# A change to a kernel

A Trainium2 kernel in raw Bass. Each change is traced through the code before it is run; then its result is given, and at the end why.

## The inputs

The reference program's inputs, by name, type and shape:

~~~text
x: float32 [64, 128, 512]
ctx_2048: float32 [64, 128, 512]
L0_attn_Wq: float32 [512, 512]
L0_attn_bq: float32 [512]
L0_attn_Wk: float32 [512, 512]
L0_attn_bk: float32 [512]
L0_attn_Wv: float32 [512, 512]
L0_attn_bv: float32 [512]
L0_attn_Wo: float32 [512, 512]
L0_attn_bo: float32 [512]
L0_xattn_Wi: float32 [1536, 16]
L0_xattn_bi: float32 [16]
L0_xattn_Wf: float32 [1536, 16]
L0_xattn_bf: float32 [16]
L0_xattn_ln_scale: float32 [512]
L0_ffn_select_weight: float32 [8, 512, 8]
L0_ffn_select_mean_diff: float32 [8, 512]
L0_ffn_imp_center: float32 [8]
L0_ffn_imp_slope: float32 [8]
L0_ffn_lora_update: float32 [8, 512, 8]
L0_ffn_lora_degen: float32 [8, 512, 8]
L0_ffn_bias_w: float32 [8, 512]
L0_ffn_debias_w: float32 [8, 512]
~~~

## The kernel

This version passes the check below. Parts that the changes do not touch are left out, as marked.

~~~python
from collections import namedtuple
from contextlib import ExitStack
import concourse.bass as bass
from concourse import mybir
ALU = mybir.AluOpType
ACT = mybir.ActivationFunctionType
AX_X = mybir.AxisListType.X
F32 = mybir.dt.float32
F32R = mybir.dt.float32r
BF16 = mybir.dt.bfloat16
P = 128
NT = 64
E = 512
CH = E // P
H = 16
D = E // H
HD = D + 1
G = 16
GW = 32 + H
NX = 8
NR = 8
NW = 2 * NX * NR + NX
NL = NX * NR + NX
LN_EPS = 1e-5
ML_EPS = 1e-6
LAGS = 6
PADS = 7
PEEL = 10
class Tile:
    def __init__(self, k, regs=None, dma=None, u=None):
        self.k, self.regs, self.dma, self.u = k, regs, dma, u
    def older(self, n):
        return Tile(self.k - n, self.regs, self.dma, self.u)
    def parity(self):
        return self.k % 2
    def real(self):
        return self.regs is not None or 0 <= self.k < NT
    def index(self):
        return self.k if self.u is None else self.u * 2 + self.k
def upto(tile, back=0):
    if tile.regs is None:
        return min(max(tile.k + 1 - back, 0), NT)
    return tile.regs[tile.k + 1 - back]
def upto_quarter(tile, j):
    if tile.regs is None:
        return 4 * tile.k + j + 1
    return tile.regs[("quarter", 4 * tile.k + j + 1)]
def landed(tile, pieces):
    if tile.dma is None:
        return 16 * pieces * (tile.k // 2 + 1)
    return tile.dma[(pieces, tile.k // 2 + 1)]
def stored(tile):
    return 16 * tile.k if tile.dma is None else tile.dma[("out", tile.k)]
def bass_decoder(nc, x, ctx, wq, wk, wv, wo, bqkv, bo, rope, ident, mask_l, mask_r, head_rows,
                 w_gate, b_gate, ln_scale, w_expert, debias, degen, expert_rows, out):
    with ExitStack() as stack:
        def sb(name, shape, dt=F32):
            return stack.enter_context(nc.sbuf_tensor(name, shape, dt))
        def sem(name):
            return stack.enter_context(nc.semaphore(name))
# ... lines 61 to 79 left out
        degen_sb = sb("degen_sb", [NL, E])
# ... lines 81 to 87 left out
        QT = sb("QT", [P, E])
        KT = sb("KT", [P, E])
        VT = sb("VT", [P, E])
        VG = sb("VG", [P, CH, P])
        neg_max = sb("neg_max", [P, 4, 4])
        ex = sb("ex", [P, 4, 4, 32])
        PT = sb("PT", [P, 4, 4, 32])
# ... lines 95 to 116 left out
        FM = sb("FM", [H, P])
# ... lines 118 to 121 left out
        m_dram = nc.dram_tensor("m_rows", (2, H, P), F32, kind="Internal").ap()
# ... lines 123 to 135 left out
        rs2 = sb("rs2", [P, 1])
        x2 = [sb(f"x2_{i}", [P, E]) for i in range(2)]
        rs2sq = sb("rs2sq", [P, 1])
        x2sq = [sb(f"x2sq{i}", [P, 1]) for i in range(2)]
# ... lines 140 to 146 left out
        f_s = sb("f_s", [P, NX])
        f_u = sb("f_u", [P, NX])
        f_v = sb("f_v", [P, NX])
        f_e = sb("f_e", [P, NX])
        f_e1 = sb("f_e1", [P, NX])
        gate = sb("gate", [P, NX])
        g_max = sb("g_max", [P, 1])
        g_key = sb("g_key", [P, NX])
        g_kmax = sb("g_kmax", [P, 1])
        g_rest = [sb(f"g_rest{i}", [P, 1]) for i in range(2)]
        L = sb("L", [P, NL])
        LT = sb("LT", [NL, P])
        y3 = [sb(f"y3_{i}", [P, E]) for i in range(2)]
        st3 = sb("st3", [P, 6])
        mv3 = sb("mv3", [P, 2])
        ve3 = sb("ve3", [P, 1])
        rs3 = sb("rs3", [P, 1])
        yo = sb("yo", [P, E])
        quad = stack.enter_context(nc.psum_tensor("quad", [P, 4, 512], F32))
        bank = {i: stack.enter_context(nc.psum_tensor(f"bank{i}", [P, 512], F32)) for i in range(4, 8)}
        once = """const_in w_in bias_step prod_set shift_ps scale_set
            shift_set pads_set high_set low_set center_set""".split()
        each = """xT_ps xhigh_sb xlow_sb q_ps k_ps v_ps QT_sb KT_sb VT_sb VG_ps VG_sb xres_sb
            S_ps max_sb sub_sb ex_sb sum_sb rec_sb exn_sb PT_sb
            O_ps Ohigh_sb Olow_sb proj_ps r1_sb st1_sb mv1_sb ve1_sb rs1_sb x1_sb
            x1T_ps x1T_sb cT_ps cT_sb c1_ps c1_sb gate_ps gs_sb gabs_sb gexp_sb gln_sb logf_sb
            Fs_sb a_sb M_sb FM_sb aT_ps acol_sb QK_ps H_ps Hs_sb sq_sb
            hn0_sb hn1_sb hn2_sb hnn_sb hvar_sb hve_sb hrs_sb y1_sb y2_sb r2_sb
            st2_sb mv2_sb ve2_sb rs2_sb x2_sb rs2sq_sb
            x2T_ps x2T_sb F_ps fz_sb fz2_sb fn1_sb fn2_sb fn3_sb fs_sb fu_sb fv_sb fe_sb fe1_sb
            gate_sb gmax_sb gkey_sb gkmax_sb oh_sb L_sb LT_ps LT_sb Y_ps y3_sb st3_sb mv3_sb
            ve3_sb rs3_sb yo_sb""".split()
        four = "Dx_sb Dm_sb C_sb".split()
        two = "x_in c_in r_in mb_in".split()
        semaphores = {n: sem(n) for n in once + each + ["y_out", "m_out"]}
        semaphores |= {n: [sem(f"{n}{j}") for j in range(4)] for n in four}
        semaphores |= {n: [sem(f"{n}{j}") for j in range(2)] for n in two}
        s = namedtuple("Semaphores", semaphores)(**semaphores)
        w_in = [[Dx[0][:, i].rearrange("p c n -> p (c n)") for i in range(CH)],
                [Dx[1][:, i].rearrange("p c n -> p (c n)") for i in range(CH)],
                [Mb[0][:, 4 * c:4 * c + 4, :].rearrange("p g n -> p (g n)") for c in range(CH)],
                [Mb[1][:, 4 * c:4 * c + 4, :].rearrange("p g n -> p (g n)") for c in range(CH)]]
        bias_in = [t[0:1, :] for t in (y3[0], y3[1], yo)]
        bias_rest = [t[0:1, :] for t in (x1[0], x1[1], x2[0])]
        consts = [
            *[(bias_in[n], bqkv[:, n * E:(n + 1) * E]) for n in range(3)], (bo_sb[:], bo.broadcast_to([P, E])), (id_sb[:], ident),
            (wg_sb[:], w_gate.rearrange("(m c p) n -> p m c n", p=P, c=CH)), (bg_sb[:], b_gate),
            (lns_sb[:], ln_scale.broadcast_to([P, E])), (wx_sb[:], w_expert.rearrange("(c p) n -> p c n", p=P)),
            (debias_sb[:], debias.rearrange("(c p) n -> p c n", p=P)), (degen_sb[:], degen),
            (xrow_sb[:], expert_rows.unsqueeze(0).broadcast_to([P, 3, NX])),
        ]
        CONST_IN = 16 * len(consts)
        def flat(t):
            return t[:].rearrange("p w v n -> p (w v n)")
        def chunks(t):
            return t[:].rearrange("p c n -> p (c n)")
        def edge(eng, t, *pairs):
            if t.regs is None:
                for semaphore, back in pairs:
                    eng.wait_ge(semaphore, upto(t, back))
        def steps(eng, step, stop=NT):
            for k in range(PEEL):
                step(Tile(k))
            with eng.Fori(PEEL // 2, stop // 2) as u:
                regs = {k: eng.snap(u * 2 + k) for k in range(-LAGS - 2, 3)}
                dma = {(n, k): eng.snap(u * (16 * n) + 16 * n * k) for n in (1, 4) for k in range(-1, 2)}
                dma |= {("out", k): eng.snap(u * 32 + 16 * k) for k in range(-LAGS, 2)}
                for k in range(2):
                    step(Tile(k, regs, dma, u))
            for k in range(stop, NT + LAGS):
                step(Tile(k))
# ... lines 218 to 220 left out
        def _(sp):
            for dst, src in consts:
                sp.dma_start(dst, src).then_inc(s.const_in, 16)
            def load_x(t):
                for w in range(4):
                    rows = xb[t.parity()][32 * w:32 * w + 32, :]
                    sp.dma_start(rows, x_v[t.index(), w]).then_inc(
                        s.x_in[t.parity()], 16)
            def load_res(t):
                sp.dma_start(xr[t.parity()][:], x[t.index()]).then_inc(s.r_in[t.parity()], 16)
            def load_ctx(t):
                sp.dma_start(cb[t.parity()][:], ctx[t.index()]).then_inc(s.c_in[t.parity()], 16)
            def store(t):
                sp.wait_ge(s.yo_sb, upto(t))
                sp.dma_start(out[t.index()], yo[:]).then_inc(s.y_out, 16)
            def spread_M(t):
                sp.wait_ge(s.M_sb, upto(t))
                edge(sp, t, (s.Dx_sb[3], 2))
                sp.dma_start(m_dram[t.parity()], M_row[:]).then_inc(s.m_out, 16)
                sp.wait_ge(s.m_out, stored(t.older(-1)))
                sp.dma_start(Mb[t.parity()][:], m_dram[t.parity()].unsqueeze(0).broadcast_to([P, H, P])).then_inc(
                    s.mb_in[t.parity()], 16)
# ... lines 243 to 249 left out
            def step(a):
# ... lines 251 to 254 left out
                if n1.real():
                    sp.wait_ge(s.cT_ps, upto(n1, 2))
                    load_ctx(n1)
                    sp.wait_ge(s.r1_sb, upto(n1, 2))
                    load_res(n1)
                if f.real():
# ... lines 261 to 266 left out
        def _(pe):
            mm = nc.tensor.matmul
            def transposes(dst, src):
                for c in range(CH):
                    last = nc.tensor.transpose(dst[:, c * P:(c + 1) * P], src[:, c * P:(c + 1) * P], id_sb[:])
                return last
            def bias(b, n):
                mm(bank[b][:], ones_bf[:], bias3[:, n * E:(n + 1) * E], start=True, stop=False)
            def high_part(b, high, n, lo, hi):
                for c in range(lo, hi):
                    mm(bank[b][:], high[:, c, :], w_high[n][:, c, :], start=False, stop=False)
                    mm(bank[b][:], high[:, c, :], w_low[n][:, c, :], start=False, stop=False)
            def low_part(b, low, n):
                for c in range(CH):
                    last = mm(bank[b][:], low[:, c, :], w_high[n][:, c, :], start=False, stop=c == CH - 1)
                return last
            def product(b, high, low, n, first):
                for c in range(CH):
                    mm(bank[b][:], high[:, c, :], w_high[n][:, c, :], start=first and c == 0, stop=False)
                    mm(bank[b][:], high[:, c, :], w_low[n][:, c, :], start=False, stop=False)
                for c in range(CH):
                    last = mm(bank[b][:], low[:, c, :], w_high[n][:, c, :], start=False, stop=c == CH - 1)
                return last
            def p_xT(t):
                pe.wait_ge(s.x_in[t.parity()], landed(t, 4))
                edge(pe, t, (s.cT_sb, 1), (s.r1_sb, 2), (s.x1T_sb, 2))
                transposes(bank[5], xb[t.parity()]).then_inc(s.xT_ps, 1)
            def p_q(t):
                if t.k == 0 and t.regs is None:
                    pe.wait_ge(s.low_set, 4)
                pe.wait_ge(s.xlow_sb, upto(t))
                edge(pe, t, (s.xhigh_sb, 0), (s.VT_sb, 1), (s.VG_sb, 1), (s.fn1_sb, 5))
                bias(4, 0)
                product(4, x_high, x_low, 0, False).then_inc(s.q_ps, 1)
            def p_k(t):
                pe.wait_ge(s.x2T_sb, upto(t, 4))
                edge(pe, t, (s.xhigh_sb, 0), (s.xlow_sb, 0), (s.Hs_sb, 3), (s.acol_sb, 2), (s.y3_sb, 6), (s.LT_sb, 6))
                bias(6, 1)
                product(6, x_high, x_low, 1, False).then_inc(s.k_ps, 1)
            def p_v(t):
                edge(pe, t, (s.xhigh_sb, 0), (s.xlow_sb, 0), (s.VG_sb, 1), (s.QT_sb, 0), (s.fn1_sb, 4))
                bias(4, 2)
                high_part(4, x_high, 2, 0, 2)
            def p_v_rest(t):
                high_part(4, x_high, 2, 2, CH)
                low_part(4, x_low, 2).then_inc(s.v_ps, 1)
            def p_VG(t):
                pe.wait_ge(s.VT_sb, upto(t))
                edge(pe, t, (s.QT_sb, 0), (s.fn1_sb, 4))
                transposes(bank[4], VT).then_inc(s.VG_ps, 1)
            def a_S(t):
                for j in range(4):
                    pe.wait_ge(s.C_sb[j], upto(t, 2))
                edge(pe, t, (s.QT_sb, 0), (s.KT_sb, 0), (s.Ohigh_sb, 1), (s.Olow_sb, 1))
                for w in range(4):
                    mm(quad[:, w, 0:P], pair_l[:], pair_r[:], start=True, stop=True, skip_group_check=True)
                for v in range(4):
                    for c in range(4):
                        cols = slice(v * P + 32 * c, v * P + 32 * c + 32)
                        for w in range(4):
                            rows = slice(32 * w, 32 * w + 32)
                            last = mm(quad[32 * c:32 * c + 32, w, 32 * v:32 * v + 32], QT[rows, cols], KT[rows, cols],
                                      start=False, stop=True, skip_group_check=True, tile_position=(32 * w, 32 * c))
                last.then_inc(s.S_ps, 1)
            def a_O(t):
                pe.wait_ge(s.pads_set, PADS)
                pe.wait_ge(s.PT_sb, upto(t))
                pe.wait_ge(s.VG_sb, upto(t))
                edge(pe, t, (s.sub_sb, 0), *[(s.C_sb[j], 2) for j in range(4)])
                for v in range(4):
                    for w in range(4):
                        for c in range(4):
                            rows = slice(32 * c, 32 * c + 32)
                            last = mm(quad[32 * w:32 * w + 32, c, 32 * v:32 * v + 32], VG[rows, v, 32 * w:32 * w + 32],
                                      PT[rows, w, v, :], start=True, stop=True, skip_group_check=True,
                                      tile_position=(32 * c, 32 * w))
                last.then_inc(s.O_ps, 1)
            def a_proj(t):
                pe.wait_ge(s.Olow_sb, upto(t))
                edge(pe, t, (s.Ohigh_sb, 0), (s.cT_sb, 0), (s.xlow_sb, -1), (s.x1T_sb, 1))
                high = O_high[:].rearrange("p (c n) -> p c n", n=P)
                low = O_low[:].rearrange("p (c n) -> p c n", n=P)
                product(5, high, low, 3, True).then_inc(s.proj_ps, 1)
            def m_cT(t):
                pe.wait_ge(s.c_in[t.parity()], landed(t, 1))
                edge(pe, t, (s.xlow_sb, 0), (s.r1_sb, 1), (s.x1T_sb, 1))
                transposes(bank[5], cb[t.parity()]).then_inc(s.cT_ps, 1)
            def m_c1(t):
                edge(pe, t, (s.cT_sb, 0), (s.gs_sb, 0), (s.Hs_sb, 1))
                for c in range(CH):
                    last = mm(bank[7][:, c * P:(c + 1) * P], cT[t.parity()][:, c, :], center[:], start=True, stop=True)
                last.then_inc(s.c1_ps, 1)
            def m_x1T(t):
                pe.wait_ge(s.x1_sb, upto(t))
                edge(pe, t, (s.cT_sb, 0), (s.xlow_sb, -1), (s.r1_sb, 0))
                transposes(bank[5], x1[t.parity()]).then_inc(s.x1T_ps, 1)
            def m_gate(t):
                pe.wait_ge(s.x1T_sb, upto(t))
                edge(pe, t, (s.cT_sb, 0), (s.c1_sb, 1), (s.Hs_sb, 2))
                for n in range(CH):
                    mm(bank[7][0:GW, 0:P], wg_sb[:, 0, n, :], x1T[t.parity()][:, n, :], start=(n == 0), stop=False)
                for n in range(CH):
                    last = mm(bank[7][0:GW, 0:P], wg_ctx[:, n, :], cT[t.parity()][:, n, :], start=False,
                              stop=(n == CH - 1))
                last.then_inc(s.gate_ps, 1)
            def m_aT(t):
                pe.wait_ge(s.pads_set, PADS)
                pe.wait_ge(s.FM_sb, upto(t))
                pe.wait_ge(s.Hs_sb, upto(t, 1))
                edge(pe, t, (s.y3_sb, 5), (s.x2T_sb, 3), (s.KT_sb, -1), (s.LT_sb, 4))
                nc.tensor.transpose(bank[6][:, 0:H], a_row[:], id_sb[0:H, 0:H])
                nc.tensor.transpose(bank[6][:, H:2 * H], FM[:], id_sb[0:H, 0:H]).then_inc(s.aT_ps, 1)
            def m_QK(t):
                for j in range(3):
                    pe.wait_ge(s.Dm_sb[j], upto(t))
                edge(pe, t, (s.x1T_sb, 0), (s.cT_sb, 0), (s.sub_sb, -1), (s.Ohigh_sb, -1), (s.Olow_sb, -1))
                for n in range(CH):
                    for j in range(4):
                        rows = slice(32 * j, 32 * j + 32)
                        last = mm(quad[:, j, n * P:(n + 1) * P], cT[t.parity()][rows, n, :], x1T[t.parity()][rows, n, :],
                                  start=True, stop=True)
                last.then_inc(s.QK_ps, 1)
            def m_H(t):
                pe.wait_ge(s.LT_sb, upto(t, 3))
                for j in range(4):
                    pe.wait_ge(s.C_sb[j], upto(t))
                edge(pe, t, (s.c1_sb, 0), (s.acol_sb, 0), (s.y3_sb, 4), (s.x2T_sb, 2), (s.KT_sb, -2), (s.gs_sb, -1))
            def heads(t, lo, hi):
                for h in range(lo, hi):
                    last = mm(bank[6 + h // 8][:, (h % 8) * HD:(h % 8 + 1) * HD], Dx[t.parity()][:, h % 4, h // 4, :],
                              c1[:, h, :], start=True, stop=True)
                return last
            def x_x2T(t):
                pe.wait_ge(s.x2_sb, upto(t))
                edge(pe, t, (s.Hs_sb, -1), (s.acol_sb, -2), (s.y3_sb, 2), (s.KT_sb, -3), (s.LT_sb, 2))
                transposes(bank[6], x2[t.parity()]).then_inc(s.x2T_ps, 1)
            def x_F(t):
                pe.wait_ge(s.x2T_sb, upto(t))
                pe.wait_ge(s.QT_sb, upto(t, -4))
                edge(pe, t, (s.VT_sb, -3), (s.VG_sb, -3))
                for c in range(CH):
                    last = mm(bank[4][:, 0:NW], x2T[:, c, :], wx_sb[:, c, :], start=(c == 0), stop=(c == CH - 1))
                last.then_inc(s.F_ps, 1)
            def x_LT(t):
                pe.wait_ge(s.L_sb, upto(t))
                pe.wait_ge(s.KT_sb, upto(t, -5))
                edge(pe, t, (s.Hs_sb, -2), (s.acol_sb, -3), (s.y3_sb, 1), (s.x2T_sb, -1))
                nc.tensor.transpose(bank[6][0:NL, 0:P], L[:], id_sb[:]).then_inc(s.LT_ps, 1)
            def x_Y(t):
                pe.wait_ge(s.acol_sb, upto(t, -4))
                edge(pe, t, (s.LT_sb, 0), (s.Hs_sb, -3), (s.x2T_sb, -1), (s.KT_sb, -5))
                mm(bank[6][:], LT[:], degen_sb[:], start=True, stop=True).then_inc(s.Y_ps, 1)
            pe.wait_ge(s.const_in, CONST_IN)
            pe.wait_ge(s.prod_set, 3)
            pe.wait_ge(s.pads_set, PADS)
            for c in range(CH):
                last = mm(bank[4][:, 0:NW], ones_f[:], wx_prod[:, c, :], start=(c == 0), stop=(c == CH - 1))
            last.then_inc(s.shift_ps, 1)
            pe.wait_ge(s.shift_set, 1)
            pe.wait_ge(s.bias_step, 15)
            pe.wait_ge(s.center_set, 11)
            def step(a):
                b, c, d, e, f, g = [a.older(n) for n in range(1, 7)]
                if c.real():
# ... lines 431 to 436 left out
                if b.real():
                    p_v(b)
                if d.real():
                    heads(d, 5, H).then_inc(s.H_ps, 1)
                if b.real():
                    p_v_rest(b)
                    m_cT(b)
                if c.real():
                    m_aT(c)
                    m_c1(c)
                if b.real():
                    p_VG(b)
                if g.real():
                    x_Y(g)
                if a.real():
                    p_xT(a)
                if b.real():
                    a_O(b)
                if e.real():
                    x_x2T(e)
                if a.real():
                    p_q(a)
                if b.real():
                    a_proj(b)
                if a.real():
                    p_k(a)
                if c.real():
                    m_QK(c)
# ... lines 465 to 472 left out
        def _(act):
            go = nc.scalar.activation
            def p_xT(t):
                act.wait_ge(s.xT_ps, upto(t))
                edge(act, t, (s.q_ps, 1), (s.k_ps, 1), (s.v_ps, 1))
                go(chunks(x_high), bank[5][:], ACT.Copy).then_inc(s.xhigh_sb, 1)
            def p_VG(t):
                act.wait_ge(s.VG_ps, upto(t))
                edge(act, t, (s.O_ps, 1))
                go(chunks(VG), bank[4][:], ACT.Copy).then_inc(s.VG_sb, 1)
            def a_exp(t):
                act.wait_ge(s.sub_sb, upto(t))
                edge(act, t, (s.sum_sb, 1), (s.PT_sb, 1))
                go(flat(ex), flat(ex), ACT.Exp).then_inc(s.ex_sb, 1)
            def a_O(t):
                act.wait_ge(s.O_ps, upto(t))
                edge(act, t, (s.proj_ps, 1))
                go(O_high[:].rearrange("p (g c n) -> p c g n", c=4, n=2),
                   quad[:, :, 0:P].rearrange("p c (g n) -> p c g n", n=2), ACT.Copy).then_inc(s.Ohigh_sb, 1)
            def m_cT(t):
                act.wait_ge(s.cT_ps, upto(t))
                edge(act, t, (s.c1_ps, 2), (s.gate_ps, 2), (s.QK_ps, 2))
                go(chunks(cT[t.parity()]), bank[5][:], ACT.Copy).then_inc(s.cT_sb, 1)
            def m_c1(t):
                act.wait_ge(s.c1_ps, upto(t))
                edge(act, t, (s.H_ps, 1))
                go(c1[:, :, 0:D], bank[7][:].rearrange("p (h d) -> p h d", d=D), ACT.Copy).then_inc(s.c1_sb, 1)
            def m_x1T(t):
                act.wait_ge(s.x1T_ps, upto(t))
                edge(act, t, (s.gate_ps, 2), (s.QK_ps, 2))
                go(chunks(x1T[t.parity()]), bank[5][:], ACT.Copy).then_inc(s.x1T_sb, 1)
            def m_gs(t):
                act.wait_ge(s.gate_ps, upto(t))
                edge(act, t, (s.gabs_sb, 1), (s.logf_sb, 1), (s.a_sb, 1))
                go(gs[:], bank[7][0:GW, 0:P], ACT.Identity, bias=bg_sb[:]).then_inc(s.gs_sb, 1)
            def m_softplus(t):
                act.wait_ge(s.gabs_sb, upto(t))
                go(g_exp[32:GW, :], g_abs[32:GW, :], ACT.Exp).then_inc(s.gexp_sb, 1)
                act.wait_ge(s.gexp_sb, upto(t))
                edge(act, t, (s.logf_sb, 1))
                go(g_ln[32:GW, :], g_exp[32:GW, :], ACT.Ln, bias=1.0).then_inc(s.gln_sb, 1)
            def m_acol(t):
                act.wait_ge(s.aT_ps, upto(t))
                edge(act, t, (s.hn0_sb, 2))
                go(a_col[t.parity()][:], bank[6][:, 0:H], ACT.Copy)
                go(eFM[t.parity()][:], bank[6][:, H:2 * H], ACT.Exp, scale=-1.0).then_inc(s.acol_sb, 1)
            def m_Dx(t, j):
                if j == 2:
                    act.wait_ge(s.mb_in[t.parity()], landed(t, 1))
                    act.wait_ge(s.acol_sb, upto(t))
                    act.wait_ge(s.H_ps, upto(t, 2))
                for n in range(CH):
                    h = 4 * n + j
                    last = go(Dx[t.parity()][:, j, n, :], Mb[t.parity()][:, h, :], ACT.Exp,
                              bias=a_col[t.parity()][:, h:h + 1], scale=-1.0)
                last.then_inc(s.Dx_sb[j], 1)
            def m_Hs(t):
                act.wait_ge(s.H_ps, upto(t))
                edge(act, t, (s.hn1_sb, 1), (s.y1_sb, 1))
                for m in range(2):
                    last = go(Hs[:, 8 * m:8 * m + 8, :], bank[6 + m][:, 0:8 * HD].rearrange("p (h d) -> p h d", d=HD),
                              ACT.Copy)
                last.then_inc(s.Hs_sb, 1)
            def r_sq(t):
                act.wait_ge(s.Hs_sb, upto(t))
                edge(act, t, (s.hvar_sb, 1))
                go(sq[:], Hs[:, :, 0:D], ACT.Square).then_inc(s.sq_sb, 1)
            def x_x2T(t):
                act.wait_ge(s.x2T_ps, upto(t))
                edge(act, t, (s.F_ps, 1))
                go(chunks(x2T), bank[6][:], ACT.Copy).then_inc(s.x2T_sb, 1)
            def x_exp(t):
                act.wait_ge(s.fv_sb, upto(t))
                edge(act, t, (s.fe1_sb, 1))
                go(f_e[:], f_v[:], ACT.Exp, scale=-1.0).then_inc(s.fe_sb, 1)
            def x_LT(t):
                act.wait_ge(s.LT_ps, upto(t))
                edge(act, t, (s.Y_ps, 1))
                go(LT[:], bank[6][0:NL, 0:P], ACT.Copy).then_inc(s.LT_sb, 1)
            nc.scalar.preload_act_table_set("natural_log_exp_and_others")
            act.wait_ge(s.const_in, CONST_IN)
            act.wait_ge(s.w_in, 16 * 4 * CH)
            act.wait_ge(s.scale_set, 1)
            for n in range(4):
                for c in range(CH):
                    last = go(w_high[n][:, c, :], w_in[n][c], ACT.Copy)
                last.then_inc(s.high_set, 1)
            act.wait_ge(s.low_set, 4)
            act.wait_ge(s.pads_set, PADS)
            def step(a):
                b, c, d, e, f = [a.older(n) for n in range(1, 6)]
                if d.real():
                    r_sq(d)
                if f.real():
                    x_exp(f)
                if b.real():
                    m_cT(b)
                if c.real():
                    m_acol(c)
                if b.real():
                    p_VG(b)
                if a.real():
                    p_xT(a)
                if b.real():
                    a_O(b)
                if c.real():
                    m_c1(c)
                    m_Dx(c, 2)
                    m_Dx(c, 0)
                    m_Dx(c, 1)
                if e.real():
                    x_x2T(e)
                if c.real():
                    m_Dx(c, 3)
                if b.real():
                    m_x1T(b)
                    m_gs(b)
                    m_softplus(b)
                if f.real():
                    x_LT(f)
                if a.real():
                    a_exp(a)
                if c.real():
                    m_Hs(c)
            steps(act, step)
        @block.gpsimd
        def _(pool):
            tt = nc.gpsimd.tensor_tensor
            def p_xres(t):
                pool.wait_ge(s.r_in[t.parity()], landed(t, 1))
                pool.wait_ge(s.r1_sb, upto(t, 2))
                tt(xr[t.parity()][:], xr[t.parity()][:], bo_sb[:], ALU.add).then_inc(s.xres_sb, 1)
            def a_scale(t):
                pool.wait_ge(s.rec_sb, upto(t))
                tt(ex[:], ex[:], w_rec[:].unsqueeze(3).broadcast_to([P, 4, 4, 32]), ALU.mult).then_inc(s.exn_sb, 1)
            def m_mask(t, j):
                pool.wait_ge(s.pads_set, PADS)
                pool.wait_ge(s.Dx_sb[j], upto(t))
                nc.gpsimd.affine_select(Dx[t.parity()][:, j], Dx[t.parity()][:, j], compare_op=ALU.is_ge, fill=0.0, base=0,
                                        pattern=[[0, CH], [1, P]],
                                        channel_multiplier=-1).then_inc(s.Dm_sb[j], 1)
            def r_pow(t):
                pool.wait_ge(s.hve_sb, upto(t))
                edge(pool, t, (s.y1_sb, 1))
                tt(h_rs[:], h_ve[:], half_neg[:], ALU.pow).then_inc(s.hrs_sb, 1)
            def r_y2(t):
                pool.wait_ge(s.y1_sb, upto(t))
                tt(r2[:], r2[:], lns_sb[:], ALU.mult).then_inc(s.y2_sb, 1)
            def r_r2(t):
                pool.wait_ge(s.y2_sb, upto(t))
                edge(pool, t, (s.x1_sb, 0))
                tt(r2[:], r2[:], x1[t.parity()][:], ALU.add).then_inc(s.r2_sb, 1)
            def rsqrt(t, ve, rs, ve_sem, rs_sem, used):
                pool.wait_ge(ve_sem, upto(t))
                edge(pool, t, (used, 1))
                tt(rs[:], ve[:], half_neg[:, 0:1], ALU.pow).then_inc(rs_sem, 1)
            pool.wait_ge(s.const_in, CONST_IN)
            nc.gpsimd.memset(half_neg[:], -0.5).then_inc(s.pads_set, 1)
            nc.gpsimd.memset(c1[:], 1.0).then_inc(s.pads_set, 1)
            tt(wg_ctx[:], wg_sb[:, 1], wg_sb[:, 2], ALU.add).then_inc(s.pads_set, 1)
            pool.wait_ge(s.pads_set, PADS)
            pool.wait_ge(s.high_set, 4)
# ... lines 635 to 664 left out
        def _(dve):
# ... lines 666 to 669 left out
            def turn(dst, b):
                return nc.vector.transpose(dst[:].rearrange("p (g h n) -> p h g n", h=H, n=2), bank[b][:])
            def p_QT(t):
                dve.wait_ge(s.q_ps, upto(t))
                edge(dve, t, (s.S_ps, 1))
                turn(QT, 4).then_inc(s.QT_sb, 1)
            def p_KT(t):
                dve.wait_ge(s.k_ps, upto(t))
                edge(dve, t, (s.S_ps, 1))
                turn(KT, 6).then_inc(s.KT_sb, 1)
            def p_VT(t):
                dve.wait_ge(s.v_ps, upto(t))
                edge(dve, t, (s.VG_ps, 1))
                turn(VT, 4).then_inc(s.VT_sb, 1)
            def p_low(t):
                dve.wait_ge(s.xhigh_sb, upto(t))
                edge(dve, t, (s.q_ps, 1), (s.k_ps, 1), (s.v_ps, 1))
                tt(chunks(x_low), bank[5][:], chunks(x_high), ALU.subtract).then_inc(s.xlow_sb, 1)
            scores = quad[:, :, 0:P].rearrange("p w (v n) -> p w v n", n=32)
            def a_max(t):
                dve.wait_ge(s.S_ps, upto(t))
                red(neg_max[:], scores, AX_X, ALU.max, negate=True).then_inc(s.max_sb, 1)
            def a_sub(t):
                dve.wait_ge(s.max_sb, upto(t))
                edge(dve, t, (s.PT_sb, 1))
                tt(ex[:], scores, neg_max[:].unsqueeze(3).broadcast_to([P, 4, 4, 32]), ALU.add).then_inc(s.sub_sb, 1)
            def a_sum(t):
                dve.wait_ge(s.ex_sb, upto(t))
                red(w_sum[:], ex[:], AX_X, ALU.add).then_inc(s.sum_sb, 1)
            def a_rec(t):
                dve.wait_ge(s.sum_sb, upto(t))
                edge(dve, t, (s.exn_sb, 1))
                nc.vector.reciprocal(w_rec[:], w_sum[:]).then_inc(s.rec_sb, 1)
            def a_PT(t):
                dve.wait_ge(s.exn_sb, upto(t))
                edge(dve, t, (s.O_ps, 1))
                nc.vector.transpose(flat(PT), flat(ex)).then_inc(s.PT_sb, 1)
            def a_low(t):
                dve.wait_ge(s.Ohigh_sb, upto(t))
                edge(dve, t, (s.proj_ps, 1))
                tt(O_low[:].rearrange("p (g c n) -> p c g n", c=4, n=2),
                   quad[:, :, 0:P].rearrange("p c (g n) -> p c g n", n=2),
                   O_high[:].rearrange("p (g c n) -> p c g n", c=4, n=2), ALU.subtract).then_inc(s.Olow_sb, 1)
            def norm_stats(t, r, st, mv, ve, st_sem, mv_sem, ve_sem):
                edge(dve, t, (ve_sem, 1))
                nc.vector.bn_stats(st[:], r[:]).then_inc(st_sem, 1)
                dve.wait_ge(s.pads_set, PADS)
                dve.wait_ge(st_sem, upto(t))
                nc.vector.bn_aggr(mv[:], st[:]).then_inc(mv_sem, 1)
                dve.wait_ge(mv_sem, upto(t))
                ts(ve[:], mv[:, 1:2], LN_EPS, None, ALU.add).then_inc(ve_sem, 1)
            def a_r1(t):
                dve.wait_ge(s.proj_ps, upto(t))
                dve.wait_ge(s.xres_sb, upto(t))
                tt(r1[:], bank[5][:], xr[t.parity()][:], ALU.add).then_inc(s.r1_sb, 1)
            def a_stats(t):
                dve.wait_ge(s.r1_sb, upto(t))
                edge(dve, t, (s.rs1_sb, 1))
                norm_stats(t, r1, st1, mv1, ve1, s.st1_sb, s.mv1_sb, s.ve1_sb)
            def a_x1(t):
                dve.wait_ge(s.rs1_sb, upto(t))
                edge(dve, t, (s.r2_sb, 2), (s.x1T_ps, 2))
                ts(x1[t.parity()][:], r1[:], mv1[:, 0:1], rs1[:], ALU.subtract, ALU.mult).then_inc(s.x1_sb, 1)
            def m_abs(t):
                dve.wait_ge(s.gs_sb, upto(t))
                edge(dve, t, (s.gexp_sb, 1))
                stt(out=g_abs[32:GW, :], in0=gs[32:GW, :], scalar=-1.0, in1=gs[32:GW, :], op0=ALU.mult,
                    op1=ALU.min).then_inc(s.gabs_sb, 1)
            def m_scan(t):
# ... lines 739 to 742 left out
                nc.vector.tensor_tensor_scan(Fs[:], log_f[:], zeros[:], 0.0, ALU.add,
                                             ALU.add).then_inc(s.Fs_sb, 1)
                dve.wait_ge(s.Fs_sb, upto(t))
                edge(dve, t, (s.aT_ps, 1))
# ... lines 747 to 752 left out
                dve.wait_ge(s.M_sb, upto(t))
                tt(FM[:], Fs[:], M_row[:], ALU.add).then_inc(s.FM_sb, 1)
            def m_C(t, j):
                dve.wait_ge(s.QK_ps, upto(t))
                dve.wait_ge(s.Dm_sb[j], upto(t))
                stt(out=Dx[t.parity()][:, j], in0=quad[:, j, :].rearrange("p (c n) -> p c n", n=P),
                    scalar=float(D) ** -0.5, in1=Dx[t.parity()][:, j], op0=ALU.mult, op1=ALU.mult).then_inc(s.C_sb[j], 1)
            def r_norm(t):
                dve.wait_ge(s.Hs_sb, upto(t))
                dve.wait_ge(s.acol_sb, upto(t))
                stt(out=h_n0[:], in0=Hs[:, :, D], scalar=-1.0, in1=eFM[t.parity()][:], op0=ALU.mult,
                    op1=ALU.max).then_inc(s.hn0_sb, 1)
                dve.wait_ge(s.hn0_sb, upto(t))
                tt(h_n1[:], Hs[:, :, D], h_n0[:], ALU.max).then_inc(s.hn1_sb, 1)
                dve.wait_ge(s.hn1_sb, upto(t))
                ts(h_n2[:], h_n1[:], ML_EPS, 1e18, ALU.add, ALU.min).then_inc(s.hn2_sb, 1)
                dve.wait_ge(s.hn2_sb, upto(t))
                stt(out=h_nn[:], in0=h_n2[:], scalar=ML_EPS, in1=h_n2[:], op0=ALU.mult, op1=ALU.mult).then_inc(s.hnn_sb, 1)
            def r_var(t):
                dve.wait_ge(s.sq_sb, upto(t))
                red(h_var[:], sq[:], AX_X, ALU.add).then_inc(s.hvar_sb, 1)
                dve.wait_ge(s.hvar_sb, upto(t))
                dve.wait_ge(s.hnn_sb, upto(t))
                edge(dve, t, (s.hrs_sb, 1))
                stt(out=h_ve[:], in0=h_var[:], scalar=1.0 / D, in1=h_nn[:], op0=ALU.mult, op1=ALU.add).then_inc(s.hve_sb, 1)
            def r_y(t):
                dve.wait_ge(s.hrs_sb, upto(t))
                dve.wait_ge(s.x2_sb, upto(t, 1))
                tt(r2[:].rearrange("p (h d) -> p h d", d=D), Hs[:, :, 0:D],
                   h_rs[:].unsqueeze(2).broadcast_to([P, H, D]), ALU.mult).then_inc(s.y1_sb, 1)
            def r_stats(t):
                dve.wait_ge(s.r2_sb, upto(t))
                edge(dve, t, (s.rs2_sb, 1))
                norm_stats(t, r2, st2, mv2, ve2, s.st2_sb, s.mv2_sb, s.ve2_sb)
            def r_x2(t):
                dve.wait_ge(s.rs2_sb, upto(t))
                tt(rs2sq[:], rs2[:], rs2[:], ALU.mult).then_inc(s.rs2sq_sb, 1)
                dve.wait_ge(s.y3_sb, upto(t, 2))
                edge(dve, t, (s.x2T_ps, 2))
                ts(x2[t.parity()][:], r2[:], mv2[:, 0:1], rs2[:], ALU.subtract, ALU.mult)
                dve.wait_ge(s.rs2sq_sb, upto(t))
                ts(x2sq[t.parity()][:], mv2[:, 1:2], rs2sq[:], float(E), ALU.mult, ALU.mult).then_inc(s.x2_sb, 1)
            nw = NX * NR
            def x_shift(t):
                dve.wait_ge(s.F_ps, upto(t))
                edge(dve, t, (s.L_sb, 1), (s.fn2_sb, 1))
                tt(fz[:], bank[4][:, 0:2 * nw], wx_shift[:, 0:2 * nw], ALU.subtract).then_inc(s.fz_sb, 1)
                stt(out=f_n1[:], in0=bank[4][:, 2 * nw:NW], scalar=-2.0, in1=wx_shift[:, 2 * nw:NW],
                    op0=ALU.mult, op1=ALU.add).then_inc(s.fn1_sb, 1)
            def x_choose(t):
                dve.wait_ge(s.fz_sb, upto(t))
                tt(fz2[:], fz[:, 0:nw].rearrange("p (n r) -> p n r", r=NR),
                   fz[:, 0:nw].rearrange("p (n r) -> p n r", r=NR), ALU.mult).then_inc(s.fz2_sb, 1)
                dve.wait_ge(s.fn1_sb, upto(t))
                dve.wait_ge(s.x2_sb, upto(t))
                ts(f_n2[:], f_n1[:], x2sq[t.parity()][:], None, ALU.add).then_inc(s.fn2_sb, 1)
                dve.wait_ge(s.fz2_sb, upto(t))
                red(f_sc[:], fz2[:], AX_X, ALU.add)
                dve.wait_ge(s.fn2_sb, upto(t))
                nc.vector.reciprocal(f_n3[:], f_n2[:]).then_inc(s.fn3_sb, 1)
                dve.wait_ge(s.fn3_sb, upto(t))
                tt(f_s[:], f_sc[:], f_n3[:], ALU.mult).then_inc(s.fs_sb, 1)
                dve.wait_ge(s.fs_sb, upto(t))
                tt(f_u[:], f_s[:], xrow_sb[:, 0, :], ALU.subtract).then_inc(s.fu_sb, 1)
                dve.wait_ge(s.fu_sb, upto(t))
                edge(dve, t, (s.fe_sb, 1))
                tt(f_v[:], f_u[:], xrow_sb[:, 1, :], ALU.mult).then_inc(s.fv_sb, 1)
            def x_gate(t):
                dve.wait_ge(s.fe_sb, upto(t))
                ts(f_e1[:], f_e[:], 1.0, None, ALU.add).then_inc(s.fe1_sb, 1)
                dve.wait_ge(s.fe1_sb, upto(t))
                nc.vector.reciprocal(gate[:], f_e1[:]).then_inc(s.gate_sb, 1)
                dve.wait_ge(s.gate_sb, upto(t))
                red(g_max[:], gate[:], AX_X, ALU.max).then_inc(s.gmax_sb, 1)
                dve.wait_ge(s.gmax_sb, upto(t))
                stt(out=g_key[:], in0=gate[:], scalar=g_max[:], in1=xrow_sb[:, 2, :], op0=ALU.is_equal,
                    op1=ALU.mult).then_inc(s.gkey_sb, 1)
                edge(dve, t, (s.y3_sb, 2))
                ts(g_rest[t.parity()][:], g_max[:], -1.0, 2.0, ALU.mult, ALU.add)
                dve.wait_ge(s.gkey_sb, upto(t))
                red(g_kmax[:], g_key[:], AX_X, ALU.max).then_inc(s.gkmax_sb, 1)
                dve.wait_ge(s.gkmax_sb, upto(t))
                edge(dve, t, (s.LT_ps, 1))
                ts(L[:, nw:NL], g_key[:], g_kmax[:], g_max[:], ALU.is_equal, ALU.mult).then_inc(s.oh_sb, 1)
                dve.wait_ge(s.oh_sb, upto(t))
                tt(L[:, 0:nw].rearrange("p (n r) -> p n r", r=NR),
                   fz[:, nw:2 * nw].rearrange("p (n r) -> p n r", r=NR),
                   L[:, nw:NL].unsqueeze(2).broadcast_to([P, NX, NR]), ALU.mult).then_inc(s.L_sb, 1)
            def x_y3(t):
                dve.wait_ge(s.Y_ps, upto(t))
                dve.wait_ge(s.x2_sb, upto(t))
                edge(dve, t, (s.yo_sb, 2))
                stt(out=y3[t.parity()][:], in0=x2[t.parity()][:], scalar=g_rest[t.parity()][:], in1=bank[6][:],
                    op0=ALU.mult, op1=ALU.add).then_inc(s.y3_sb, 1)
            def x_stats(t):
                dve.wait_ge(s.y3_sb, upto(t))
                edge(dve, t, (s.rs3_sb, 1))
                norm_stats(t, y3[t.parity()], st3, mv3, ve3, s.st3_sb, s.mv3_sb, s.ve3_sb)
            def x_yo(t):
                dve.wait_ge(s.rs3_sb, upto(t))
                dve.wait_ge(s.y_out, stored(t))
                ts(yo[:], y3[t.parity()][:], mv3[:, 0:1], rs3[:], ALU.subtract, ALU.mult).then_inc(s.yo_sb, 1)
            nc.vector.memset(bias3[:], 0.0)
            nc.vector.memset(zeros[:], 0.0).then_inc(s.pads_set, 1)
            nc.vector.memset(ones_f[:], 1.0).then_inc(s.pads_set, 1)
            nc.vector.memset(ones_bf[:], 1.0).then_inc(s.pads_set, 1)
# ... lines 859 to 870 left out
            dve.wait_ge(s.center_set, 11)
            tt(center[:], center[:], id_sb[:], ALU.add).then_inc(s.pads_set, 1)
            dve.wait_ge(s.w_in, 16 * 4 * CH)
            for c in range(CH):
                ts(w_in[0][c], w_in[0][c], float(D) ** -0.5, None, ALU.mult)
            ts(bias_in[0], bias_in[0], float(D) ** -0.5, None, ALU.mult).then_inc(s.scale_set, 1)
            dve.wait_ge(s.scale_set, 1)
            for n in range(3):
# ... lines 879 to 887 left out
            for c in range(CH):
                middle = wx_sb[:, c, 2 * nw:NW]
                tt(wx_prod[:, c, 0:nw].rearrange("p (n r) -> p n r", r=NR),
                   wx_sb[:, c, 0:nw].rearrange("p (n r) -> p n r", r=NR),
                   middle.unsqueeze(2).broadcast_to([P, NX, NR]), ALU.mult)
                last = tt(wx_prod[:, c, nw:2 * nw].rearrange("p (n r) -> p n r", r=NR),
                          wx_sb[:, c, nw:2 * nw].rearrange("p (n r) -> p n r", r=NR),
                          debias_sb[:, c, :].unsqueeze(2).broadcast_to([P, NX, NR]), ALU.mult)
            last.then_inc(s.prod_set, 1)
            tt(wx_prod[:, :, 2 * nw:NW], wx_sb[:, :, 2 * nw:NW], wx_sb[:, :, 2 * nw:NW],
               ALU.mult).then_inc(s.prod_set, 2)
            dve.wait_ge(s.shift_ps, 1)
            nc.vector.tensor_copy(wx_shift[:], bank[4][:, 0:NW]).then_inc(s.shift_set, 1)
# ... lines 901 to 906 left out
            def step(a):
# ... lines 908 to 911 left out
                if f.real():
                    x_choose(f)
                if b.real():
                    a_sum(b)
                    a_rec(b)
                if d.real():
                    r_norm(d)
                if b.real():
                    p_VT(b)
                    a_PT(b)
                if d.real():
                    r_var(d)
                if g.real():
                    x_y3(g)
                if a.real():
                    p_low(a)
                if e.real():
                    r_x2(e)
                if g.real():
                    x_stats(g)
                if b.real():
                    a_low(b)
                if d.real():
                    r_y(d)
                if f.real():
                    x_gate(f)
                if a.real():
                    p_QT(a)
                if b.real():
                    a_r1(b)
# ... lines 942 to 959 left out
def kernel(**inputs):
# ... lines 961 to 971 left out
    scale = D ** -0.5
# ... lines 973 to 982 left out
    def flat(a):
        return a.transpose(1, 0, 2).reshape(E, NX * NR)
    def gate_rows(a_i, a_f):
        rows = np.zeros((GW, a_i.shape[1]), a_i.dtype)
        rows[0:H], rows[32:GW] = a_i, a_f
        return rows
# ... lines 989 to 1009 left out
    for name, a in arrays.items():
        a = np.ascontiguousarray(a)
        ins[f"in_{name}"] = a
        args[name] = nc.dram_tensor(f"in_{name}", a.shape, mybir.dt.from_np(a.dtype), kind="ExternalInput").ap()
    out = nc.dram_tensor("out_dram", (NT, P, E), F32, kind="ExternalOutput").ap()
# ... lines 1015 to 1017 left out
~~~

## The check

Each version is built for the chip and then run in the instruction-level simulator with its race detector on. The run must end, and the outputs must be finite and agree with the reference within bounds. A version can fail by a data race, a semaphore race, a deadlock, NaN or inf, wrong values, a read of memory that it has not written, or a refusal by the build. The simulator fills memory that was never written with NaN and refuses most reads of bytes that still belong to an earlier tile. The race detector takes semaphore waits and drains, with what follows from them, as order. Queue order serves between TensorE's matmuls and transposes, except in the row-tile case below; on another engine it does not order a compute instruction's write after an earlier compute instruction's read, whatever the distance. It also counts as data races, when nothing orders them, two engines on one PSUM bank and 32-partition quadrant, reads included; two matmuls from different row tiles of one tiling mode into one bank and quadrant; and two Pool instructions in which different Q7 cores both read or both write the same 16 partitions, the cores being counted from each operand's start partition. A wait on an engine's compute instruction covers its earlier compute instructions. Most reads of SBUF or PSUM bytes last written under another tensor's name are refused, padding included.

## Change 1, to the kernel above

~~~diff
--- before.py
+++ after.py
@@ -156,6 +156,7 @@
         g_rest = [sb(f"g_rest{i}", [P, 1]) for i in range(2)]
         L = sb("L", [P, NL])
         LT = sb("LT", [NL, P])
+        x2r = sb("x2r", [P, E])
         y3 = [sb(f"y3_{i}", [P, E]) for i in range(2)]
         st3 = sb("st3", [P, 6])
         mv3 = sb("mv3", [P, 2])
@@ -175,7 +176,7 @@
             st2_sb mv2_sb ve2_sb rs2_sb x2_sb rs2sq_sb
             x2T_ps x2T_sb F_ps fz_sb fz2_sb fn1_sb fn2_sb fn3_sb fs_sb fu_sb fv_sb fe_sb fe1_sb
             gate_sb gmax_sb gkey_sb gkmax_sb oh_sb L_sb LT_ps LT_sb Y_ps y3_sb st3_sb mv3_sb
-            ve3_sb rs3_sb yo_sb""".split()
+            ve3_sb rs3_sb yo_sb x2r_sb grest_sb""".split()
         four = "Dx_sb Dm_sb C_sb".split()
         two = "x_in c_in r_in mb_in".split()
         semaphores = {n: sem(n) for n in once + each + ["y_out", "m_out"]}
@@ -549,6 +550,10 @@
                 act.wait_ge(s.LT_ps, upto(t))
                 edge(act, t, (s.Y_ps, 1))
                 go(LT[:], bank[6][0:NL, 0:P], ACT.Copy).then_inc(s.LT_sb, 1)
+            def x_rest(t):
+                act.wait_ge(s.grest_sb, upto(t))
+                edge(act, t, (s.x2_sb, 0), (s.y3_sb, 1))
+                go(x2r[:], x2[t.parity()][:], ACT.Copy, scale=g_rest[t.parity()][:]).then_inc(s.x2r_sb, 1)
             nc.scalar.preload_act_table_set("natural_log_exp_and_others")
             act.wait_ge(s.const_in, CONST_IN)
             act.wait_ge(s.w_in, 16 * 4 * CH)
@@ -590,6 +595,7 @@
                     m_softplus(b)
                 if f.real():
                     x_LT(f)
+                    x_rest(f)
                 if a.real():
                     a_exp(a)
                 if c.real():
@@ -787,8 +793,8 @@
             def r_x2(t):
                 dve.wait_ge(s.rs2_sb, upto(t))
                 tt(rs2sq[:], rs2[:], rs2[:], ALU.mult).then_inc(s.rs2sq_sb, 1)
-                dve.wait_ge(s.y3_sb, upto(t, 2))
-                edge(dve, t, (s.x2T_ps, 2))
+                dve.wait_ge(s.x2r_sb, upto(t, 2))
+                edge(dve, t, (s.x2T_ps, 2), (s.fn2_sb, 2))
                 ts(x2[t.parity()][:], r2[:], mv2[:, 0:1], rs2[:], ALU.subtract, ALU.mult)
                 dve.wait_ge(s.rs2sq_sb, upto(t))
                 ts(x2sq[t.parity()][:], mv2[:, 1:2], rs2sq[:], float(E), ALU.mult, ALU.mult).then_inc(s.x2_sb, 1)
@@ -827,8 +833,8 @@
                 dve.wait_ge(s.gmax_sb, upto(t))
                 stt(out=g_key[:], in0=gate[:], scalar=g_max[:], in1=xrow_sb[:, 2, :], op0=ALU.is_equal,
                     op1=ALU.mult).then_inc(s.gkey_sb, 1)
-                edge(dve, t, (s.y3_sb, 2))
-                ts(g_rest[t.parity()][:], g_max[:], -1.0, 2.0, ALU.mult, ALU.add)
+                edge(dve, t, (s.x2r_sb, 2))
+                ts(g_rest[t.parity()][:], g_max[:], -1.0, 2.0, ALU.mult, ALU.add).then_inc(s.grest_sb, 1)
                 dve.wait_ge(s.gkey_sb, upto(t))
                 red(g_kmax[:], g_key[:], AX_X, ALU.max).then_inc(s.gkmax_sb, 1)
                 dve.wait_ge(s.gkmax_sb, upto(t))
@@ -840,10 +846,9 @@
                    L[:, nw:NL].unsqueeze(2).broadcast_to([P, NX, NR]), ALU.mult).then_inc(s.L_sb, 1)
             def x_y3(t):
                 dve.wait_ge(s.Y_ps, upto(t))
-                dve.wait_ge(s.x2_sb, upto(t))
+                dve.wait_ge(s.x2r_sb, upto(t))
                 edge(dve, t, (s.yo_sb, 2))
-                stt(out=y3[t.parity()][:], in0=x2[t.parity()][:], scalar=g_rest[t.parity()][:], in1=bank[6][:],
-                    op0=ALU.mult, op1=ALU.add).then_inc(s.y3_sb, 1)
+                tt(y3[t.parity()][:], bank[6][:], x2r[:], ALU.add).then_inc(s.y3_sb, 1)
             def x_stats(t):
                 dve.wait_ge(s.y3_sb, upto(t))
                 edge(dve, t, (s.rs3_sb, 1))
@@ -921,12 +926,12 @@
                     a_PT(b)
                 if d.real():
                     r_var(d)
+                if e.real():
+                    r_x2(e)
                 if g.real():
                     x_y3(g)
                 if a.real():
                     p_low(a)
-                if e.real():
-                    r_x2(e)
                 if g.real():
                     x_stats(g)
                 if b.real():
~~~

### Trace

**Step 1. The diff, hunk by hunk.**
1. `x2r = sb("x2r", [P, E])`: one new SBUF buffer, 2 KiB per partition, single copy.
2. Semaphores `x2r_sb` and `grest_sb` join `each`.
3. New ACT function `x_rest`: waits `grest_sb`, edges on `x2_sb` and `y3_sb`, writes `x2r` from `x2[parity]` with scale `g_rest[parity]`.
4. ACT step: `x_rest(f)` after `x_LT(f)`.
5. `r_x2`: the `y3_sb` wait (back 2) becomes `x2r_sb` (back 2); an edge on `fn2_sb` (back 2) is added.
6. `x_gate`: the edge before `g_rest` becomes `x2r_sb`, and the write increments `grest_sb`.
7. `x_y3`: the `x2_sb` wait becomes `x2r_sb`; the op becomes a `tt` of `bank[6]` and `x2r`.
8. DVE step: `r_x2(e)` moves from after `p_low(a)` to before `x_y3(g)`.

**Step 2. Resources and legality.** The printed lists give 98 `each` names, 11 `once`, 2 single, 12 from `four` and 8 from `two`: 131 semaphores. The ACT op reads a [P, 512] SBUF tile with a [P, 1] scale. The Trainium skill's ScalarE page allows a per-partition pointer scale. The new DVE `tt` has one PSUM input and one SBUF input, fp32, all from partition 0. No operand is out of place.

**Step 3. Is `x2r` written before its first read?** For tile 0, `x_rest` runs in ACT step 5 (f = a-5) and increments `x2r_sb` to 1. `x_y3(0)` runs in DVE step 6 and waits for `upto` = 1. The read follows the write of the same name.

**Step 4. Can `x_rest(t)` overwrite `x2r` while `x_y3(t-1)` still reads it?** Inside the `Fori`, `edge` emits nothing, since it acts only `if t.regs is None`. The remaining wait is `grest_sb` at t+1. In DVE step t+5, `x_y3(g)` with g = t-1 comes before `x_gate(f)` with f = t. A wait on a compute instruction covers its engine's earlier compute instructions, so the `grest_sb` increment orders the read. The write of `x2(t)`, in DVE step t+4, is covered too.

**Step 5. `g_rest` reuse.** `x_gate(t)` in step t+5 overwrites the slot that `x_rest(t-2)` read. DVE has already met `x2r_sb` = t-1 in `r_x2(t)` of step t+4. That wait is a plain `wait_ge`, so it is present in the loop.

**Step 6. `x2` and `x2sq` reuse.** `r_x2(t)` overwrites tile t-2. The ACT reader is covered by `dve.wait_ge(s.x2r_sb, upto(t, 2))`. The PE transpose of t-2 came before `F_ps(t-2)`, which DVE met in `x_shift(t-2)` before the gate of t-2; `grest_sb` and then `x2r_sb` carry that order. The DVE read of `x2sq` at `fn2_sb(t-2)` is earlier than `grest_sb(t-2)`, so the same wait covers it, edge or no edge.

**Step 7. Deadlock from the new waits?** In step a, `r_x2(e)` needs `x2r` of tile a-6, which ACT makes in step a-1 from DVE's `x_gate` of step a-1. `x_y3(g)` needs the same tile. Both look backwards. `rs2_sb(e)` already had to arrive before `x_stats(g)`. The Pool step order is left out; no printed line makes `rs2` of e depend on `y3` of g or on `xlow` of a.

**Step 8. What did the old position of `r_x2` order?** Previously DVE ran `x_y3(g)`, `p_low(a)`, `r_x2(e)`, so `x2_sb(e)` implied that `y3(g)` had finished. PE uses `x2_sb` in `x_x2T`:

`pe.wait_ge(s.x2_sb, upto(t))`
`edge(pe, t, ..., (s.y3_sb, 2), ...)`
`transposes(bank[6], x2[t.parity()])`

This writes all 512 columns of bank 6. `x_y3(g)` reads all of `bank[6][:]`, with g = e-2. Does anything still order that read before the transpose?

**Step 9. Peeled trips.** At a = 6, e = 2 and g = 0. `Tile(2)` has `regs` None, so the edge waits for `y3_sb >= upto(2, back 2)` = 1. That is `y3(0)`, and the bank is safe. At a = 9, e = 5 and the wait is for 4, which covers g = 3. The tail also uses plain `Tile(k)` and has the edge.

**Step 10. First loop trip.** `eng.Fori(PEEL // 2, stop // 2)` starts at u = 5, so k = 0 is a = 10, e = 6, g = 4. `Tile(k, regs, dma, u)` and its `older` copies carry `regs`, so the `y3_sb` edge vanishes. PE order is `x_Y(4)` writing bank 6, `p_xT(10)`, `a_O(9)`, `x_x2T(6)` writing bank 6. The plain waits after `x_Y(4)` are:
- `x_in` for tile 10: a DMA load. The only DMA that follows `y3(4)` is `store(4)`, behind `yo(4)`. `x_yo(g)` is not among the printed calls before `p_QT(a)`, which itself needs `xT(10)`; so this load cannot depend on it.
- `PT_sb` for tile 9: DVE `a_PT(b)`, issued before `r_x2(e)` and `x_y3(g)`.
- `VG_sb` for tile 9: ACT `p_VG(b)`. The ACT calls before it in the step wait on `Hs_sb`, `fv_sb`, `cT_ps`, `aT_ps` and `VG_ps`, and none follows `y3(4)`.
- `x2_sb` = 7: DVE `r_x2(6)`, now issued before `x_y3(4)`.

None implies `y3_sb` = 5. `Y_ps(4)` orders the read after `x_Y(4)` only, not before the next writer.

**Step 11. Can it be real?** Once `x2_sb` reaches 7, PE may transpose into bank 6 while DVE starts or runs `x_y3(4)`. Both touch bank 6 in all four quadrants. The Trainium skill's PSUM page calls a TensorE write against a VectorE read of one bank and quadrant a collision. The next plain wait on the way to bank 6 is in `p_k(a)`, on `x2T_sb`, after the transpose. It is too late. k = 1 (a = 11) has the same gap, and so does every later loop trip.

**Step 12. Other moved orders.** `r_x2(e)` still reads `r2` and `mv2` before `r_y(d)` rewrites `r2`. `p_low(a)` keeps its own `xhigh_sb` wait and touches bank 5. Nothing further opens there.

**Step 13. Weighing.** Prologue and peel should run clean. The missing order first appears at a = 10, on bank 6 between `x_x2T(6)` and `x_y3(4)`, and no schedule adds an order that the waits do not. A refusal of the ACT scale is a small residual possibility. Wrong values would be only a consequence of the same race. The forecast is a data race on PSUM bank 6 inside the loop.

Verdict before the run: it fails with a data race (chance of passing: 5 in 100).

### Result

The version failed with a data race.

~~~text
PsumBankConflict: PSUM bank conflict (core 0): PE WRITE(bank6) and the earlier DVE READ(bank6) both use PSUM bank 6, partitions 0-31, and nothing orders them: the earlier instruction is DVE instruction #500 and engine PE is only synchronized with DVE instructions through #499.
Prior Instruction I-7302 : DVE TensorTensor wait:S[x2r_sb]>=R[DVE_tmp_7294] out=[dt.float32@y3_0_set:[[512, 128], [1, 512]]] in=[dt.float32@bank6_set:[[512, 128], [1, 512]], dt.float32@x2r_set:[[512, 128], [1, 512]]] op=AluOpType.add  update:S[y3_sb]++1
Current Instruction I-3697 :  PE Matmult wait:S[x2_sb]>=R[PE_tmp_3694] out=[dt.float32@bank6_set:[[512, 128], [1, 128]]] in=[dt.float32@id_sb_set:[[128, 128], [1, 128]], dt.float32@x2_0_set:[[512, 128], [1, 128]]] start_tensor_calc=True stop_tensor_calc=True is_transpose=True tile_size=(128, 128) tile_position=(0, 0) 
~~~

## Trying a fix

Step 10 found it: DVE #500 is `x_y3` reading `bank6` and updating `y3_sb`; PE is synchronized only through #499, which its `x2_sb` wait reaches. The moved `r_x2(e)` set it off. A plain `y3_sb` wait in `x_x2T` restores the order and keeps the move.

~~~diff
--- before.py
+++ after.py
@@ -400,5 +400,6 @@
             def x_x2T(t):
                 pe.wait_ge(s.x2_sb, upto(t))
-                edge(pe, t, (s.Hs_sb, -1), (s.acol_sb, -2), (s.y3_sb, 2), (s.KT_sb, -3), (s.LT_sb, 2))
+                pe.wait_ge(s.y3_sb, upto(t, 2))
+                edge(pe, t, (s.Hs_sb, -1), (s.acol_sb, -2), (s.KT_sb, -3), (s.LT_sb, 2))
                 transposes(bank[6], x2[t.parity()]).then_inc(s.x2T_ps, 1)
             def x_F(t):
~~~

The wait now holds in every loop trip before PE touches bank 6, and the later writers follow it in PE's queue. `x_y3(g)` needs `Y_ps(g)`, which PE issues before this wait, and `x2r_sb` from the previous step, so no cycle is visible. The register for back 2 lies within the snapped range. What remains is a second order lost by the move in left-out lines, or a register limit; both look less likely than a pass. Chance of passing: 86 in 100.

The patched version passed the check.

The pass confirms that the plain `y3_sb` wait orders the bank 6 pair; the patched version was not run on a chip. The patch cures the fault and keeps the change, but the transpose of `x2(e)` waits again for `y3(g)`, as it did before change 1. Moving `r_x2(e)` back would also serve, at the cost of that hunk. The forecast's "before PE touches bank 6" is false: `m_aT` and `x_Y` write bank 6 earlier in the trip.

## Why change 1 failed

The deciding rule is from the check, repeated by the message: unordered accesses by two engines to one PSUM bank and quadrant are a race, reads included. Before change 1, DVE issued `r_x2(e)` after `x_y3(g)`, so the plain `x2_sb` wait covered the read. A chip could be harmed: the Trainium skill's PSUM page gives a collision error and wrong reads when such accesses overlap, and a completed transpose would replace Y.

The trace in hindsight. Step 10, with steps 8 and 9, decided it. The recount holds: 131 semaphores, e = 6, g = 4, `x2_sb` = 7. Step 10's "The plain waits after `x_Y(4)` are" omits `a_O`'s `pads_set` wait, a setup count that orders nothing here. Its "The only DMA that follows `y3(4)` is `store(4)`" is false: `load_res` of tile 11 waits for `r1_sb` of tile 9, and DVE issues `a_r1(b)` after `x_y3(g)` in that same step. Step 11's "The next plain wait on the way to bank 6 is in `p_k(a)`" is false too: `p_q` comes first with `pe.wait_ge(s.xlow_sb, upto(t))`, and `p_low(a)` follows `x_y3(g)`. It still comes after the transpose. Step 10's conclusion about the x load and step 7's on the Pool order rested on left-out lines. The message settles the first for this pair. For the second, the patched version keeps the new DVE order and the new waits, and its run ended without a deadlock.

To carry over. When a producer is moved ahead of another instruction on its engine, list every consumer whose wait on that producer also covered the overtaken instruction. Then check whether the waits that remain, also inside a loop where peeled-only edges vanish, still order each consumer's accesses against those of the overtaken instruction, here to one PSUM bank.
